# A change to a kernel

A Trainium2 kernel in raw Bass. Each change is traced through the code before it is run; then its result is given, and at the end why.

## The inputs

From the reference program:

~~~python
kernel_name = 'mk_prb_d1_jaxref_r4_3f738c'
~~~

The reference program's inputs, by name, type and shape:

~~~text
L0_attn_hidden_states: float32 [2, 1024, 1024]
L0_attn_q_weight: float32 [1024, 1024]
L0_attn_q_scale: float32 [1024]
L0_attn_k_weight: float32 [256, 1024]
L0_attn_k_scale: float32 [256]
L0_attn_v_weight: float32 [256, 1024]
L0_attn_v_scale: float32 [256]
L0_attn_o_weight: float32 [1024, 1024]
L0_attn_o_scale: float32 [1024]
L0_ffn_gate_w: int32 [1024, 3584]
L0_ffn_gate_z: int32 [8, 3584]
L0_ffn_gate_s: float32 [8, 3584]
L0_ffn_up_w: int32 [1024, 3584]
L0_ffn_up_z: int32 [8, 3584]
L0_ffn_up_s: float32 [8, 3584]
L0_ffn_down_w: int32 [3584, 1024]
L0_ffn_down_z: int32 [28, 1024]
L0_ffn_down_s: float32 [28, 1024]
~~~

## The kernel

This version passes the check below. Parts that the changes do not touch are left out, as marked.

~~~python
import concourse.bass as bass
from concourse import mybir
from contextlib import ExitStack
P = 128
T, H = 2048, 1024
S = 1024
KT = H // P
I = 3584
IT = I // P
PAIRS = IT // 2
D = 32
FQ, FK = 8, 2
NC = T // 512
NX = T // P
EPS = 1e-5
FMAX = 3.4028234663852886e38
XS = 256.0
QB = 4096.0
MU = 16384.0
UNITS, STEPS = 32, 512
LEAD = 27
PIECES = 6 * IT
HALVES = 2
RING = 4
FLOOR = 2.0 ** -60
RMAX = bass.bass_isa.ReduceOp.max
def round_of(u, kt):
    return 8 * u + kt
def duo_of(u, j, hp):
    return 8 * u + 2 * j + hp
GU_VISITS = 8 * IT
DN_VISITS = 2 * 2 * IT
HALF_VISITS = GU_VISITS + DN_VISITS
TURNS = (1, 2)
def gu_visit(hf, t, g):
    return HALF_VISITS * hf + 16 * (t // 2) + 2 * g + t % 2
def dn_visit(hf, oh, it, s):
    return HALF_VISITS * hf + GU_VISITS + 2 * IT * oh + 2 * it + s
DN_BLOCKS = 2 * (IT // 4)
HALF_BLOCKS = IT + DN_BLOCKS
def gu_block(hf, t):
    return HALF_BLOCKS * hf + t
def dn_block(hf, oh, q):
    return HALF_BLOCKS * hf + IT + (IT // 4) * oh + q
def block_visit(k):
    hf, j = k // HALF_BLOCKS, k % HALF_BLOCKS
    if j < IT:
        return gu_visit(hf, j, KT - 1)
    oh, q = (j - IT) // (IT // 4), (j - IT) % (IT // 4)
    return dn_visit(hf, oh, 4 * q + 3, 1)
class Tally:
    def __init__(self, sem):
        self.sem, self.base, self.n = sem, 0, 0
    def inc(self, ins):
        self.n += 1
        return ins.then_inc(self.sem, 1)
    def value(self):
        return self.base + self.n
    def enter(self, start, i, per):
        self.base, self.n = start + i * per, 0
    def leave(self, total):
        self.base, self.n = 0, total
def layer_kernel(nc, x, wq, sq, wk, sk, wv, sv, wo, so, gw, gz, gs, uw, uz, us, dw, dz, ds, out, zscr, wscr, yscr, kscr, vscr, rscr):
    f32, f16, i32 = mybir.dt.float32, mybir.dt.float16, mybir.dt.int32
    ALU = mybir.AluOpType
    ACT = mybir.ActivationFunctionType
    AX = mybir.AxisListType.X
    add, sub, mult, amin, amax, iseq = ALU.add, ALU.subtract, ALU.mult, ALU.min, ALU.max, ALU.is_equal
    ctx = ExitStack()
    with ctx:
        def sb(name, shape, dt=f32):
            return ctx.enter_context(nc.sbuf_tensor(name, shape, dt))
        def sem(name):
            return ctx.enter_context(nc.semaphore(name))
# ... lines 75 to 77 left out
        zone_b = zone[:, 64 * 256:139 * 256]
        def view(zone, kb, words, dt=f32):
            v = zone[:, kb * 256:kb * 256 + words]
            return v if dt == f32 else v.bitcast(dt)
        xs = view(zone_a, 0, 16384).rearrange("p (n c) -> p n c", n=NX)
        znat = view(zone_b, 12, 3072, i32)[0:IT, :]
        zf16 = view(zone_b, 24, 1536, f16)[0:IT, :]
        bn = view(zone_b, 30, NX * 12).rearrange("p (n c) -> p n c", n=NX)
# ... lines 86 to 92 left out
        rv2 = view(zone_b, 64, 1024).rearrange("p (n c) -> p n c", n=2)
        fin = view(zone_b, 68, 512, i32)
        qz = view(zone_a, 0, 16384, f16).rearrange("p (g h c) -> p g h c", g=16, h=2)
        vz = view(zone_b, 0, 4096).rearrange("p (g k d) -> p g k d", g=16, k=8)
        kz = view(zone_b, 16, 4096, f16).rearrange("p (n h c) -> p n h c", n=4, h=2)
        prob = view(zone_b, 0, 8192).rearrange("p (n c) -> p n c", n=8)
        qst = view(zone_b, 32, 3072, f16).rearrange("p (n h c) -> p n h c", n=3, h=4)
        kst = view(zone_b, 44, 1024, f16).rearrange("p (n c) -> p n c", n=2)
        vst = view(zone_b, 48, 512).rearrange("p (n k d) -> p n k d", n=2, k=8)
        num = view(zone_b, 56, 1024).rearrange("p (n c) -> p n c", n=2)
        den = view(zone_b, 60, 1024).rearrange("p (n c) -> p n c", n=2)
        duo = [view(zone_b, kb, 1024) for kb in (52, 64, 68)]
        wst = view(zone_b, 72, 512, i32)
        zone_d = zone_b[:, 74 * 256:75 * 256]
        mxs = zone_d[:, 0:64].rearrange("p (n h c) -> p n h c", n=2, h=2)
        mhl = zone_d[:, 64:80].bitcast(f16)
        ones = zone_d[:, 80:112]
        dcp = zone_d[:, 112:144].rearrange("p (n c) -> p n c", n=2)
        woT = view(zone_b, 32, 4096, f16).rearrange("p (k c) -> p k c", k=KT)
        woraw = view(zone_b, 48, 2048).rearrange("p (n c) -> p n c", n=2)
        wosg = view(zone_b, 64, 1024, f16).rearrange("p (n c) -> p n c", n=2)
        yo2 = view(zone_b, 64, 1024).rearrange("p (n c) -> p n c", n=2)
        fino = view(zone_b, 68, 1024, i32).rearrange("p (n c) -> p n c", n=2)
        ro = view(zone_b, 0, 2048).rearrange("p (n c) -> p n c", n=4)
        snat_g = view(zone_b, 0, 1024)[0:IT, :].rearrange("t (g c) -> t g c", g=KT)
# ... lines 118 to 122 left out
        def x_half(hf):
            return xT[:, hf].rearrange("p h k t -> p (h k t)").bitcast(f32)
        def sums(hf, oh):
            return x_half(hf)[:, 4096 * oh:4096 * oh + 4096].rearrange("p (o c) -> p o c", o=4)
        def rows(hf, n):
            if hf == 0:
                return view(zone, 96 + 8 * (n % 2), 2048).rearrange("p (b c) -> p b c", b=4)
            return x_half(0)[:, 2048 * n:2048 * n + 2048].rearrange("p (b c) -> p b c", b=4)
        id32 = sb("id32", [P, P])
        id16 = sb("id16", [P, P], f16)
        zone_c = sb("zone_c", [P, 736])
        zst = zone_c[:, 0:512].bitcast(f16).rearrange("p (n c) -> p n c", n=2)
        mrow = zone_c[:, 512:640].bitcast(f16).rearrange("p (n c) -> p n c", n=2)
        tab = zone_c[:, 0:IT * 16].rearrange("p (t m g) -> p t m g", t=IT, m=2)
# ... lines 137 to 139 left out
        def cols(a, n):
            return sm[:, a:a + n]
# ... lines 142 to 149 left out
        dinv = view(zone_b, 14, 224).rearrange("p (t o) -> p t o", t=IT)
        few = view(zone_b, 15, 448, i32)
        flo = view(zone_b, 17, 64)
        own = view(zone_b, 18, 64)
        ps = ctx.enter_context(nc.psum_tensor("ps", [P, 8, 512], f32))
        def bank16(b):
            return ps[:, b, :].bitcast(f16)
        names = """x_in0 x_in1 x_in2 x_in3 w_in0 w_in1 par_in snat_in znat_in z_out ident sgn_done abs_done wT_pe wT_out
            stat_ok std_ok norm_ok xc_ok xp_ok h_ok l_ok xh_pe xl_pe xh_out xl_out snat_pe z_ok pmx_ok pmr_ok
            cm_ok cmr_ok fac_ok chain
            qkv_pe y_ok r_ok h2_ok lq_ok vr_ok v_pe v_out
            kv_out q_in0 q_in1 q_in2 m_in0 m_in1 m_in2 k_in0 k_in1 v_in0 v_in1 const_ok
            s_pe max_ok mhl_ok m_pe mrow_ok st_pe exp_ok pv_pe dn_pe sum_ok ev_ok evd_ok
            dc_in0 dc_in1 rc_ok rs_out rb_in0 rb_in1 mu_ok oh_ok ol_ok
            piece_in sub_ok wz_out0 wz_out1 wgu_in0 wgu_in1 wd_in evb_ok
            wo_in0 wo_in1 wosgn_ok woabs_ok woT_pe woT_out co_ok o_pe yo_ok ro_ok acc_ok
            y_out0 y_out1 y_out2 y_out3 wr_in0 wr_in1 wr_in2 wr_in3
            first_pe second_pe act_ok dve_ok hi_ok lo_ok add_ok y_in0 y_in1 y_in2 y_in3 xr_in0 xr_in1 turn_pe turn_ok out_ok""".split()
        s = {n: sem(n) for n in names}
        WSRC = [(wq, i * P) for i in range(FQ)] + [(wk, i * P) for i in range(FK)] + [(wv, i * P) for i in range(FK)]
        NW = len(WSRC)
        QKV = [10, 11] + list(range(10))
        block = ctx.enter_context(nc.Block())
        @block.sync
        def _(sp):
            w_sem = [s["w_in0"], s["w_in1"]]
            def load_x(bt):
                for i in range(4 * bt, 4 * bt + 4):
                    b, r0 = i // 8, (i % 8) * P
                    sp.dma_start(xs[:, i, :], x[b, r0:r0 + P, :]).then_inc(s[f"x_in{bt}"], 16)
            def load_w(k):
                if k >= 2:
                    sp.wait_ge(s["sgn_done"], k - 1)
                    sp.wait_ge(s["abs_done"], k - 1)
                src, w0 = WSRC[k]
                sp.dma_start(wraw[:, k % 2, :], src[w0:w0 + P, :]).then_inc(w_sem[k % 2], 16)
            load_x(0)
            load_w(0)
# ... lines 188 to 206 left out
            def load_q(u):
                g, c0, buf = u // 2, 512 * (u % 2), u % 3
                for part, to in ((0, 0), (1, 32), (0, 64)):
                    for h in range(4):
                        sp.dma_start(qst[to:to + 32, buf, h, :], qz[32 * h:32 * h + 32, g, part, c0:c0 + 512]
                                     ).then_inc(s[f"q_in{buf}"], 16)
            def load_k(g):
                for part, to in ((0, 0), (0, 32), (1, 64)):
                    sp.dma_start(kst[to:to + 32, g % 2, :], kscr[g // 4, part, 32 * (g % 4):32 * (g % 4) + 32, :]
                                 ).then_inc(s[f"k_in{g % 2}"], 16)
            def load_v(g):
                sp.dma_start(vst[:, g % 2, :, :].rearrange("p k d -> p (k d)"), vscr[g, :, :]).then_inc(s[f"v_in{g % 2}"], 16)
            def load_m(u):
                sp.wait_ge(s["mrow_ok"], u + 1)
                for part in range(2):
                    sp.dma_start(qst[96 + part:97 + part, u % 3, :, :].rearrange("a h (q c) -> a (h q) c", q=4),
                                 mrow[16 * part:16 * part + 16, u % 2, :]).then_inc(s[f"m_in{u % 3}"], 16)
            def store_kv(b):
                sp.dma_start(kscr[2 * b:2 * b + 2].rearrange("n h p c -> p n h c"), kz[:, 2 * b:2 * b + 2, :, :]
                             ).then_inc(s["kv_out"], 16)
                sp.dma_start(vscr[8 * b:8 * b + 8].rearrange("g p c -> p g c"),
                             vz[:, 8 * b:8 * b + 8, :, :].rearrange("p g k d -> p g (k d)")).then_inc(s["kv_out"], 16)
            def compact_sums(u):
                sp.wait_ge(s["evd_ok"], u + 1)
                for h in range(4):
                    sp.dma_start(dcp[32 * h:32 * h + 32, u % 2, :],
                                 den[32 * h:32 * h + 1, u % 2, :].rearrange("a (j i) -> a j i", i=16)
                                 ).then_inc(s[f"dc_in{u % 2}"], 16)
            def store_inverse(u):
                sp.wait_ge(s["rc_ok"], u + 1)
                sp.dma_start(rscr[u, :].rearrange("(p i) -> p i", i=16), dcp[:, u % 2, :]).then_inc(s["rs_out"], 16)
            def spread_inverse(u):
                sp.wait_ge(s["rs_out"], 16 * (u + 1))
                for h in range(4):
                    sp.dma_start(den[32 * h:32 * h + 32, u % 2, :], rscr[u, 512 * h:512 * h + 512].partition_broadcast(32)
                                 ).then_inc(s[f"rb_in{u % 2}"], 16)
# ... lines 243 to 251 left out
            load_v(0)
            load_q(2)
            load_k(1)
            sp.wait_ge(s["lq_ok"], 40 + 1)
            sp.wait_ge(s["h2_ok"], 40)
            sp.wait_ge(s["v_out"], 8)
            store_kv(1)
            load_m(0)
            def load_piece(p):
                t, m, j = p // 6, p % 6 // 2, p % 2
                if m < 2:
                    src = (gw, uw)[m].rearrange("(g p) i -> p g i", p=P)[:, 4 * j:4 * j + 4, t * P:(t + 1) * P]
                    dst = wst.rearrange("p (g c) -> p g c", g=4)
                else:
                    src, dst = dw[t * P:(t + 1) * P, j * 512:(j + 1) * 512], wst
                sp.dma_start(dst, src).then_inc(s["piece_in"], 16)
                sp.dma_start(zst[:, j, :], zscr[t, m, j * 512:(j + 1) * 512].partition_broadcast(P)
                             ).then_inc(s["piece_in"], 16)
            def store_piece(p):
                t, m, j = p // 6, p % 6 // 2, p % 2
                sp.dma_start(wscr[t, m, :, j * 512:(j + 1) * 512], zst[:, j, :]).then_inc(s[f"wz_out{j}"], 16)
            def next_piece(p):
                sp.wait_ge(s["sub_ok"], p + 1)
                if p + 1 < PIECES:
                    if p >= 1:
                        sp.wait_ge(s[f"wz_out{(p + 1) % 2}"], 16 * ((p + 1) // 2))
                    load_piece(p + 1)
                store_piece(p)
            sp.wait_ge(s["z_out"], 16)
            load_piece(0)
            for e in range(STEPS):
                u, k = e // 16, e % 16
                if e % 3 == 0 and e // 3 < PIECES:
                    next_piece(e // 3)
                if u % 2 == 0 and k == 2 and u + 2 < UNITS:
                    if u:
                        sp.wait_ge(s["pv_pe"], round_of(u, 0))
                    load_v(u // 2 + 1)
                if k == 5 and u:
                    compact_sums(u - 1)
                if k == 7 and u + 1 < UNITS:
                    load_m(u + 1)
                if k == 11 and u:
                    store_inverse(u - 1)
                if k == 13 and u:
                    spread_inverse(u - 1)
                if k == 14 and u + 3 < UNITS:
                    sp.wait_ge(s["st_pe"], 16 * u + 16)
                    load_q(u + 3)
                    if u % 2 == 1:
                        if u == 11:
                            sp.wait_ge(s["kv_out"], 64)
                        load_k(u // 2 + 2)
            compact_sums(UNITS - 1)
            sp.wait_ge(s["pv_pe"], 8 * UNITS)
            sp.wait_ge(s["dn_pe"], 4 * UNITS)
            sp.wait_ge(s["sub_ok"], PIECES)
            sp.dma_start(snat_g, gs.rearrange("g (t c) -> t g c", c=P)).then_inc(s["snat_in"], 16)
            sp.dma_start(snat_u, us.rearrange("g (t c) -> t g c", c=P)).then_inc(s["snat_in"], 16)
            sp.dma_start(snat_d, ds).then_inc(s["snat_in"], 16)
            wo_sem = [s["wo_in0"], s["wo_in1"]]
            for i in range(FQ):
                if i == 2:
                    store_inverse(UNITS - 1)
                    spread_inverse(UNITS - 1)
                if i >= 2:
                    sp.wait_ge(s["wosgn_ok"], i - 1)
                    sp.wait_ge(s["woabs_ok"], i - 1)
                sp.dma_start(woraw[:, i % 2, :], wo[i * P:(i + 1) * P, :]).then_inc(wo_sem[i % 2], 16)
            def load_block(k):
                hf, j, buf = k // HALF_BLOCKS, k % HALF_BLOCKS, k % RING
                if j < IT:
                    src = wscr[j, 0:2, :, :].rearrange("m p c -> p m c")
                    dst = ring[:, buf, :].rearrange("p (m c) -> p m c", m=2)
                else:
                    oh, q = (j - IT) // (IT // 4), (j - IT) % (IT // 4)
                    src = wscr[4 * q:4 * q + 4, 2, :, 512 * oh:512 * oh + 512].rearrange("t p c -> p t c")
                    dst = ring[:, buf, :].rearrange("p (t c) -> p t c", t=4)
                if k >= RING:
                    sp.wait_ge(s["second_pe"], block_visit(k - RING) + 1)
                sp.dma_start(dst, src).then_inc(s[f"wr_in{buf}"], 16)
            def store_y(ot, m0, b):
                for s2 in range(2):
                    sp.wait_ge(s["acc_ok"], m0 + s2 + 3)
                    sp.nop(nofuse=True)
                    sp.dma_start(yscr[bass.ds(ot, 1), :, b * S + s2 * 512:b * S + s2 * 512 + 512].rearrange("a p c -> p (a c)"),
                                 ro[:, 2 * b + s2, :]).then_inc(s[f"y_out{2 * b + s2}"], 16)
            def load_sums(hf, oh):
                src = yscr[4 * oh:4 * oh + 4, :, hf * S:(hf + 1) * S].rearrange("o p c -> p o c")
                sp.dma_start(sums(hf, oh), src).then_inc(s[f"y_in{2 * hf + oh}"], 16)
            def rows_of(of, hf, n):
                oh, th = n // 2, n % 2
                return of[hf, 512 * th:512 * th + 512, 512 * oh:512 * oh + 512].rearrange("(b p) c -> p b c", p=P)
            def load_rows(hf, n):
                sp.dma_start(rows(hf, n), rows_of(x, hf, n)).then_inc(s[f"xr_in{n % 2}"], 16)
            def store_rows(hf, n):
                sp.wait_ge(s["turn_ok"], 4 * (4 * hf + n) + 4)
                sp.dma_start(rows_of(out, hf, n), rows(hf, n)).then_inc(s["out_ok"], 16)
            for j in range(2):
                sp.wait_ge(s[f"wz_out{j}"], 16 * (PIECES // 2))
            sp.wait_ge(s["woT_pe"], FQ)
            sp.wait_ge(s["woabs_ok"], FQ)
            load_block(0)
            load_block(1)
            for b in range(2):
                if b == 1:
                    sp.wait_ge(s["ol_ok"], UNITS)
                    load_block(2)
                    load_block(3)
# ... lines 361 to 372 left out
            def turn_rows(j, n):
                sp.wait_ge(s["second_pe"], dn_visit(0, 1, IT - 1, 1) + 1)
                load_rows(0, n)
                load_rows(0, n + 1)
                load_block(gu_block(1, 2 * j + 2))
                load_block(gu_block(1, 2 * j + 3))
                store_rows(0, n)
                store_rows(0, n + 1)
                sp.wait_ge(s["out_ok"], 16 * (n + 2))
# ... lines 382 to 395 left out
        def _(pool):
# ... lines 397 to 414 left out
            def add_pair(u, j, hp):
                n, e = duo_of(u, j, hp), 16 * u + 4 * j + hp
                pool.wait_ge(s["exp_ok"], e + 3)
                if n >= 3:
                    pool.wait_ge(s["dn_pe"], (n - 3) // 2 + 1)
                nc.gpsimd.tensor_tensor(duo[n % 3], prob[:, e % 8, :], prob[:, (e + 2) % 8, :], add).then_inc(s["sum_ok"], 1)
            def divide(u):
                pool.wait_ge(s[f"rb_in{u % 2}"], 64 * (u // 2 + 1))
                nc.gpsimd.tensor_tensor(num[:, u % 2, :], num[:, u % 2, :], den[:, u % 2, :], mult).then_inc(s["mu_ok"], 1)
            def tail_of(u):
                pool.wait_ge(s["oh_ok"], u + 1)
                c0 = 512 * (u % 2)
                nc.gpsimd.tensor_tensor(qz[:, u // 2, 1, c0:c0 + 512], num[:, u % 2, :], qz[:, u // 2, 0, c0:c0 + 512], sub
                                        ).then_inc(s["ol_ok"], 1)
            for u in range(UNITS):
                if u >= 2:
                    divide(u - 2)
                for j in range(4):
                    for hp in range(2):
                        add_pair(u, j, hp)
                    if u >= 2 and j == 0:
                        tail_of(u - 2)
            for u in range(UNITS - 2, UNITS):
                divide(u)
                tail_of(u)
            pool.wait_ge(s["pmx_ok"], 1)
            nc.gpsimd.partition_all_reduce(pmr, pmx, P, RMAX).then_inc(s["pmr_ok"], 1)
            pool.wait_ge(s["pmx_ok"], 2)
            nc.gpsimd.partition_all_reduce(pmr2, pmx2, P, RMAX).then_inc(s["pmr_ok"], 1)
            for j in range(4):
                pool.wait_ge(s[f"y_out{j}"], 16 * FQ + 16)
            def split_hidden(hf, t):
                n = IT * hf + t
                pool.wait_ge(s["dve_ok"], gu_visit(hf, t, KT - 1) + 1)
                nc.gpsimd.tensor_copy(hT[:, t, 0, :], sil[:, t % 2, :]).then_inc(s["hi_ok"], 1)
                pool.wait_ge(s["hi_ok"], n + 1)
                nc.gpsimd.tensor_tensor(hT[:, t, 1, :], sil[:, t % 2, :], hT[:, t, 0, :], sub).then_inc(s["lo_ok"], 1)
            def add_attention(hf, oh, s2):
                pool.wait_ge(s["act_ok"], dn_visit(hf, oh, IT - 1, s2) + 1)
                pool.wait_ge(s[f"y_in{2 * hf + oh}"], 16)
                to = sums(hf, oh)[:, 2 * s2, :]
                nc.gpsimd.tensor_tensor(to, to, sil[:, s2, :], add).then_inc(s["add_ok"], 1)
            for hf in range(HALVES):
                for t in range(IT):
                    if hf == 1 and t == 24:
                        pool.wait_ge(s["out_ok"], 16 * 4)
                    split_hidden(hf, t)
# ... lines 462 to 465 left out
        def _(act):
            A = nc.scalar.activation
            w_sem = [s["w_in0"], s["w_in1"]]
            def evac_x(i):
                act.wait_ge(s["xh_pe"], i + 1)
                A(xT[:, i // 8, 0, :, (i % 8) * P:(i % 8 + 1) * P], bank16(2 + 2 * (i % 2)).rearrange("p (k c) -> p k c", k=KT),
                  ACT.Copy).then_inc(s["xh_out"], 1)
                act.wait_ge(s["xl_pe"], i + 1)
                A(xT[:, i // 8, 1, :, (i % 8) * P:(i % 8 + 1) * P], bank16(3 + 2 * (i % 2)).rearrange("p (k c) -> p k c", k=KT),
                  ACT.Copy).then_inc(s["xl_out"], 1)
            def signs(bt):
                for k in range(3 * bt, 3 * bt + 3):
                    act.wait_ge(w_sem[k % 2], 16 * (k // 2 + 1))
                    if k >= 1:
                        act.wait_ge(s["wT_pe"], k)
                    A(wsg, wraw[:, k % 2, :], ACT.Sign).then_inc(s["sgn_done"], 1)
            def deviation(bt):
                act.wait_ge(s["stat_ok"], bt + 1)
                A(sd_, ve, ACT.Sqrt).then_inc(s["std_ok"], 1)
            signs(0)
            deviation(0)
            for bt in range(4):
                if bt + 1 < 4:
                    signs(bt + 1)
                for i in range(4 * bt, 4 * bt + 4):
                    if i % 4 == 2 and bt + 1 < 4:
                        deviation(bt + 1)
                    act.wait_ge(s["xc_ok" if i % 4 < 2 else "xp_ok"], 2 * bt + i % 2 + 1)
# ... lines 494 to 503 left out
            def act_qkv(b2, s2):
                c = 2 * b2 + s2
                for p in range(12):
                    f = QKV[p]
                    act.wait_ge(s["qkv_pe"], 12 * c + p + 1)
                    act.wait_ge(s["r_ok"], 12 * c + p + 1)
                    A(y2[:, p % 2, :], ps[:, p % 6, :], ACT.Copy, scale=cc[:, f:f + 1]).then_inc(s["y_ok"], 1)
                    if p >= 3:
                        head(c, b2, s2, p - 1)
                head(c, b2, s2, 11)
            def head(c, b2, s2, p):
                f = QKV[p]
                act.wait_ge(s["r_ok"], 12 * c + p + 3)
                src, k = (r2[:, p % 2, :], 0 if f < 8 else 1)
                if f < 8:
                    dst = qz[:, bass.ds(b2 * 8 + f, 1), 0, s2 * 512:(s2 + 1) * 512].rearrange("p a c -> p (a c)")
                else:
                    dst = kz[:, bass.ds(b2 * 2 + (f - 8), 1), 0, s2 * 512:(s2 + 1) * 512].rearrange("p a c -> p (a c)")
                act.nop(nofuse=True)
                A(dst, src, ACT.Copy, scale=fac[:, k:k + 1]).then_inc(s["h2_ok"], 1)
            with act.Fori(0, 2) as b2:
                act_qkv(b2, 0)
                act_qkv(b2, 1)
            def exp_step(e):
                act.wait_ge(s["st_pe"], e + 1)
                if e >= 8:
                    u, kt = (e - 8) // 16, (e - 8) % 16 // 2
                    act.wait_ge(s["pv_pe"], round_of(u, kt) + 1)
                    act.wait_ge(s["sum_ok"], duo_of(u, kt // 2, e % 2) + 1)
                A(prob[:, e % 8, :].rearrange("p (a c) -> p a c", a=2), ps[:, 2 + 2 * (e % 2):4 + 2 * (e % 2), :],
                  ACT.Exp, scale=gam[:, 0:1]).then_inc(s["exp_ok"], 1)
            def evacuate_values(u):
                act.wait_ge(s["pv_pe"], round_of(u, 7) + 1)
                if u >= 2:
                    act.wait_ge(s["ol_ok"], u - 1)
                A(num[:, u % 2, :], ps[:, 6, :], ACT.Copy).then_inc(s["ev_ok"], 1)
            def evacuate_sums(u):
                act.wait_ge(s["dn_pe"], 4 * u + 4)
                if u >= 2:
                    act.wait_ge(s["mu_ok"], u - 1)
                A(den[:, u % 2, :], ps[:, 7, :], ACT.Copy).then_inc(s["evd_ok"], 1)
            def head_of(u):
                act.wait_ge(s["mu_ok"], u + 1)
                c0 = 512 * (u % 2)
                A(qz[:, u // 2, 0, c0:c0 + 512], num[:, u % 2, :], ACT.Copy).then_inc(s["oh_ok"], 1)
            act.wait_ge(s["kv_out"], 64)
            exp_step(0)
            exp_step(1)
            for e in range(STEPS):
                u, k = e // 16, e % 16
                if e + 2 < STEPS:
                    exp_step(e + 2)
                if k == 0 and u:
                    evacuate_values(u - 1)
                if k == 4 and u:
                    evacuate_sums(u - 1)
                if k == 8 and u >= 2:
                    head_of(u - 2)
            evacuate_values(UNITS - 1)
            evacuate_sums(UNITS - 1)
            head_of(UNITS - 2)
            wo_sem = [s["wo_in0"], s["wo_in1"]]
            for i in range(FQ):
                if i == 4:
                    head_of(UNITS - 1)
                act.wait_ge(wo_sem[i % 2], 16 * (i // 2 + 1))
                if i >= 2:
                    act.wait_ge(s["woT_pe"], i - 1)
                A(wosg[:, i % 2, :], woraw[:, i % 2, :], ACT.Sign).then_inc(s["wosgn_ok"], 1)
            act.wait_ge(s["co_ok"], 1)
            act.sem_inc(s["yo_ok"], 2)
            def act_oproj(ot, m0):
                for s2 in range(2):
                    act.wait_ge(s["o_pe"], m0 + s2 + 1)
                    act.wait_ge(s["acc_ok"], m0 + s2 + 1)
                    act.nop(nofuse=True)
                    A(yo2[:, s2, :], ps[:, s2, :], ACT.Copy,
                      scale=cc[:, bass.ds(ot + 12, 1)]).then_inc(s["yo_ok"], 1)
# ... lines 582 to 585 left out
            def act_gate(hf, t, g):
# ... lines 587 to 591 left out
                else:
                    if IT * hf + t >= 2:
                        act.wait_ge(s["lo_ok"], IT * hf + t - 1)
                    if t < 2 and hf == 1:
                        act.wait_ge(s["add_ok"], 4)
                    A(sil[:, s2, :].rearrange("p (a c) -> p a c", a=2), pair, ACT.Silu,
                      scale=tab[:, t, 0, g:g + 1]).then_inc(s["act_ok"], 1)
            def act_down(hf, oh, it, s2):
                o = 4 * oh + 2 * s2
                pair = ps[:, 4 * s2:4 * s2 + 2, :]
                act.wait_ge(s["first_pe"], dn_visit(hf, oh, it, s2) + 1)
                if it < IT - 1:
                    A(pair, pair, ACT.Copy, scale=dtab[:, it, o:o + 1]).then_inc(s["act_ok"], 1)
                else:
                    act.wait_ge(s["lo_ok"], IT * (hf + 1))
                    if oh:
                        act.wait_ge(s["add_ok"], 4 * hf + s2 + 1)
                    A(sil[:, s2, :].rearrange("p (a c) -> p a c", a=2), pair, ACT.Copy,
                      scale=dtab[:, it, o:o + 1]).then_inc(s["act_ok"], 1)
# ... lines 611 to 620 left out
        def _(dve):
            V = nc.vector
            ch = Tally(s["chain"])
            def settle():
                dve.wait_ge(s["chain"], ch.value())
            w_sem = [s["w_in0"], s["w_in1"]]
            def weights(bt):
                for k in range(3 * bt, 3 * bt + 3):
                    dve.wait_ge(w_sem[k % 2], 16 * (k // 2 + 1))
                    V.tensor_reduce(ssum[:, k:k + 1], wraw[:, k % 2, :], AX, add,
                                    apply_absolute_value=True).then_inc(s["abs_done"], 1)
                    dve.wait_ge(s["wT_pe"], k + 1)
                    V.tensor_copy(wT[:, :, k * P:(k + 1) * P],
                                  bank16(k % 2).rearrange("p (k c) -> p k c", k=KT)).then_inc(s["wT_out"], 1)
# ... lines 635 to 671 left out
            def row_tails(tiles):
                for i in tiles:
                    dve.wait_ge(s["h_ok"], i + 1)
                    if i >= 2:
                        dve.wait_ge(s["xl_pe"], i - 1)
                    V.scalar_tensor_tensor(lst[:, i % 2, :], xs[:, i, :], fl[:, i:i + 1], hst[:, i % 2, :],
                                           mult, sub).then_inc(s["l_ok"], 1)
            weights(0)
            statistics(0)
# ... lines 681 to 693 left out
            def channel_scales(a, b):
                ch.inc(V.tensor_scalar(cc[:, a:b], ssum[:, a:b], 1.0 / H, 1e-8, mult, amax))
                settle()
                ch.inc(V.tensor_tensor(cc[:, a:b], cc[:, a:b], spar[:, a:b], mult))
                settle()
                ch.inc(V.tensor_scalar(cc[:, a:b], cc[:, a:b], FMAX, -FMAX, amin, amax))
                settle()
# ... lines 701 to 717 left out
            def guard(y, r, f):
                ch.inc(V.tensor_scalar(r, y, 1e6, -1e6, amin, amax))
                ch.inc(V.tensor_scalar(f, y, 0.0, 0.0, mult, iseq))
                settle()
                dve.nop(nofuse=True)
                return V.copy_predicated(r, f, y)
# ... lines 724 to 726 left out
            def dve_qkv(b2, s2):
                c = 2 * b2 + s2
                for p in range(12):
                    dve.wait_ge(s["y_ok"], 12 * c + p + 7)
                    dve.wait_ge(s["r_ok"], 12 * c + p + 2)
                    if p >= 2:
                        dve.wait_ge(s["lq_ok"], 10 * c + max(p - 3, 0) + 1)
                    dst = rv2[:, p, :] if p < 2 else r2[:, p % 2, :]
                    guard(y2[:, p % 2, :], dst, fin).then_inc(s["r_ok"], 1)
                    if p < 2:
                        dve.wait_ge(s["r_ok"], 12 * c + p + 3)
                        V.tensor_scalar(dst, dst, fac[:, 2:3], None, mult).then_inc(s["vr_ok"], 1)
                    if p >= 3:
                        tail(c, b2, s2, p - 1)
                    if p == 7:
                        for fv in range(2):
                            dve.wait_ge(s["v_pe"], 2 * c + fv + 1)
                            src = ps[:, 6 + fv, :].rearrange("p (t g d) -> p g t d", t=4, g=4)
                            to = vz[:, bass.ds(b2 * 8 + fv * 4, 4), 4 * s2:4 * s2 + 4, :]
                            dve.nop(nofuse=True)
                            V.tensor_copy(to, src).then_inc(s["v_out"], 1)
                tail(c, b2, s2, 11)
            def tail(c, b2, s2, p):
                f = QKV[p]
                dve.wait_ge(s["h2_ok"], 10 * c + p - 1)
                k = 0 if f < 8 else 1
                z, f0 = (qz, b2 * 8 + f) if f < 8 else (kz, b2 * 2 + (f - 8))
                hd = z[:, bass.ds(f0, 1), 0, s2 * 512:(s2 + 1) * 512].rearrange("p a c -> p (a c)")
                to = z[:, bass.ds(f0, 1), 1, s2 * 512:(s2 + 1) * 512].rearrange("p a c -> p (a c)")
                V.scalar_tensor_tensor(to, r2[:, p % 2, :], fac[:, k:k + 1], hd, mult, sub).then_inc(s["lq_ok"], 1)
            with dve.Fori(0, 2) as b2:
                ch.enter(ch0, b2, 48)
# ... lines 759 to 762 left out
            def row_max(i):
                u = i // 16
                if i % 16 == 0 and u >= 2:
                    dve.wait_ge(s["mhl_ok"], u - 1)
                for half in range(2):
                    dve.wait_ge(s["s_pe"], 2 * i + half + 1)
                    V.tensor_reduce(mxs[:, u % 2, half, i % 16:i % 16 + 1], ps[:, half, :], AX, amax).then_inc(s["max_ok"], 1)
            def split_max(u):
                dve.wait_ge(s["max_ok"], 32 * u + 32)
                m = mxs[:, u % 2, 0, :]
                ch.inc(V.tensor_tensor(m, m, mxs[:, u % 2, 1, :], amax))
                settle()
                ch.inc(V.tensor_scalar(mhl[:, 0:16], m, -1.0 / MU, None, mult))
                settle()
                V.scalar_tensor_tensor(mhl[:, 16:32], m, -1.0 / MU, mhl[:, 0:16], mult, sub).then_inc(s["mhl_ok"], 1)
            def copy_rows(u):
                dve.wait_ge(s["m_pe"], u + 1)
                V.tensor_copy(mrow[0:32, u % 2, :], ps[0:32, 7, 0:64].bitcast(f16)).then_inc(s["mrow_ok"], 1)
            def dequantise(p):
                dve.wait_ge(s["piece_in"], 32 * (p + 1))
                V.tensor_tensor(zst[:, p % 2, :], wst, zst[:, p % 2, :], sub).then_inc(s["sub_ok"], 1)
            def invert(u):
                dve.wait_ge(s[f"dc_in{u % 2}"], 64 * (u // 2 + 1))
                V.reciprocal(dcp[:, u % 2, :], dcp[:, u % 2, :]).then_inc(s["rc_ok"], 1)
            for i in range(LEAD):
                row_max(i)
                if i == 15:
                    split_max(0)
                if i == 17:
                    copy_rows(0)
            for e in range(STEPS):
                u, k = e // 16, e % 16
                if e + LEAD < STEPS:
                    row_max(e + LEAD)
                if k == 4 and u + 1 < UNITS:
                    split_max(u + 1)
                if k == 6 + 1 and u + 1 < UNITS:
                    copy_rows(u + 1)
                if k == 10 and u:
                    invert(u - 1)
                if e % 3 == 0 and e // 3 < PIECES:
                    dequantise(e // 3)
            wo_sem = [s["wo_in0"], s["wo_in1"]]
            def output_magnitude(i):
                dve.wait_ge(wo_sem[i % 2], 16 * (i // 2 + 1))
                V.tensor_reduce(ssum[:, 12 + i:13 + i], woraw[:, i % 2, :], AX, add,
                                apply_absolute_value=True).then_inc(s["woabs_ok"], 1)
            invert(UNITS - 1)
            for i in range(2):
                output_magnitude(i)
            for i in range(FQ):
# ... lines 814 to 824 left out
            for j in range(2):
                dve.wait_ge(s[f"wz_out{j}"], 16 * (PIECES // 2))
            ch.inc(V.tensor_scalar(tab.rearrange("p t m g -> p m g t"),
                                   ps[:, 6, 0:448].rearrange("p (m g t) -> p m g t", m=2, g=KT), 1.0 / XS, None, mult))
# ... lines 829 to 834 left out
            def limited(table, sizes, wide, mask):
                ch.inc(V.scalar_tensor_tensor(sizes, table, -1.0, table, mult, amax))
                settle()
                ch.inc(V.tensor_tensor(mask, sizes, wide, ALU.is_lt))
                settle()
                dve.nop(nofuse=True)
                ch.inc(V.copy_predicated(table, mask, wide))
                settle()
# ... lines 843 to 882 left out
            def dve_oproj(ot, m0, b):
                for s2 in range(2):
                    dve.wait_ge(s["yo_ok"], m0 + s2 + 3)
                    dve.wait_ge(s[f"y_out{2 * b + s2}"], ot * 16 + 16)
                    dve.wait_ge(s["acc_ok"], m0 + s2 + 1)
                    guard(yo2[:, s2, :], ro[:, 2 * b + s2, :], fino[:, s2, :]).then_inc(s["acc_ok"], 1)
# ... lines 889 to 894 left out
            def dve_up(hf, t, g):
                v, s2 = gu_visit(hf, t, g), t % 2
                pair = ps[:, 4 * s2 + 2:4 * s2 + 4, :]
                dve.wait_ge(s["second_pe"], v + 1)
                if g < KT - 1:
                    V.tensor_scalar(pair, pair, tab[:, t, 1, g:g + 1], None, mult).then_inc(s["dve_ok"], 1)
                else:
                    dve.wait_ge(s["act_ok"], v + 1)
                    h = sil[:, s2, :].rearrange("p (a c) -> p a c", a=2)
                    V.scalar_tensor_tensor(h, pair, tab[:, t, 1, g:g + 1], h, mult, mult).then_inc(s["dve_ok"], 1)
            def dve_down(hf, oh, it, s2):
                o = 4 * oh + 2 * s2 + 1
                pair = ps[:, 4 * s2 + 2:4 * s2 + 4, :]
                dve.wait_ge(s["second_pe"], dn_visit(hf, oh, it, s2) + 1)
                if it < IT - 1:
                    V.tensor_scalar(pair, pair, dtab[:, it, o:o + 1], None, mult).then_inc(s["dve_ok"], 1)
                else:
                    dve.wait_ge(s[f"y_in{2 * hf + oh}"], 16)
                    to = sums(hf, oh)[:, 2 * s2 + 1, :].rearrange("p (a c) -> p a c", a=2)
                    V.scalar_tensor_tensor(to, pair, dtab[:, it, o:o + 1], to, mult, add).then_inc(s["dve_ok"], 1)
            def dve_turn(hf, n, s2):
                m, th = 4 * hf + n, n % 2
                dve.wait_ge(s[f"xr_in{n % 2}"], 16 * (n // 2 + 1) if hf == 0 else 16 * 4)
                for b in range(4):
                    i = 8 * hf + 4 * th + b
                    dve.wait_ge(s["turn_pe"], 4 * m + b + 1)
                    V.scalar_tensor_tensor(rows(hf, n)[:, b, :], ps[:, 4 * s2 + b, :], mark[:, i:i + 1], rows(hf, n)[:, b, :],
                                           add, add).then_inc(s["turn_ok"], 1)
# ... lines 923 to 937 left out
        def _(pe):
            MM = nc.tensor.matmul
            TR = nc.tensor.transpose
            pe.wait_ge(s["ident"], 4)
            def weight_transposes(bt):
                for k in range(3 * bt, 3 * bt + 3):
                    pe.wait_ge(s["sgn_done"], k + 1)
                    if k >= 2:
                        pe.wait_ge(s["wT_out"], k - 1)
                    for t in range(KT):
                        last = TR(bank16(k % 2)[:, t * P:(t + 1) * P], wsg[:, t * P:(t + 1) * P], id16[:])
                    last.then_inc(s["wT_pe"], 1)
# ... lines 950 to 967 left out
            def pe_qkv(b2, s2):
                c = 2 * b2 + s2
                for p in range(12):
                    f = QKV[p]
                    pe.wait_ge(s["y_ok"], 12 * c + p + 1)
                    for kt in range(KT):
                        for part in range(2):
                            at = (part * KT + kt) * S + s2 * 512
                            last = MM(ps[:, p % 6, :], wT[:, kt, f * P:(f + 1) * P],
                                      xflat[:, bass.ds(b2 * (2 * KT * S) + at, 512)],
                                      start=(kt == 0 and part == 0), stop=(kt == KT - 1 and part == 1))
                    last.then_inc(s["qkv_pe"], 1)
                    if p == 5:
# ... lines 981 to 988 left out
            def row_scores(i, half):
                u = i // 16
                if i % 16 == 0 and half == 0:
                    pe.wait_ge(s[f"q_in{u % 3}"], 192 * (u // 3 + 1))
                    if u % 2 == 0:
                        pe.wait_ge(s[f"k_in{u // 2 % 2}"], 48 * (u // 4 + 1))
                if i:
                    pe.wait_ge(s["max_ok"], 2 * (i - 1) + half + 1)
                MM(ps[:, half, :], qst[0:96, u % 3, i % 16 // 4, i % 4 * P:(i % 4 + 1) * P],
                   kst[0:96, u // 2 % 2, half * 512:(half + 1) * 512], start=True, stop=True).then_inc(s["s_pe"], 1)
            def maxima_rows(u):
                pe.wait_ge(s["mhl_ok"], u + 1)
                if u >= 2:
                    pe.wait_ge(s["evd_ok"], u - 1)
                TR(ps[0:32, 7, 0:64].bitcast(f16), mhl[:, 0:32], id16[:]).then_inc(s["m_pe"], 1)
            def key_scores(e):
                u, kt, hp = e // 16, e % 16 // 2, e % 2
                if e % 16 == 0:
                    pe.wait_ge(s[f"m_in{u % 3}"], 32 * (u // 3 + 1))
                if e >= 2:
                    pe.wait_ge(s["exp_ok"], e - 1)
                for a in range(2):
                    last = MM(ps[:, 2 + 2 * (e % 2) + a, :], kst[0:98, u // 2 % 2, kt * P:(kt + 1) * P],
                              qst[0:98, u % 3, 2 * hp + a, :], start=True, stop=True)
                last.then_inc(s["st_pe"], 1)
            def values(u, kt):
                pe.wait_ge(s["exp_ok"], 16 * u + 2 * kt + 2)
                if kt == 0:
                    if u % 2 == 0:
                        pe.wait_ge(s[f"v_in{u // 2 % 2}"], 16 * (u // 4 + 1))
                    if u:
                        pe.wait_ge(s["ev_ok"], u)
                for h in range(4):
                    last = MM(ps[32 * h:32 * h + 32, 6, :], vst[:, u // 2 % 2, kt, :],
                              prob[:, (2 * kt + h // 2) % 8, h % 2 * 512:(h % 2 + 1) * 512], start=(kt == 0), stop=(kt == 7))
                last.then_inc(s["pv_pe"], 1)
            def pair_sums(u, j):
                n = duo_of(u, j, 0)
                pe.wait_ge(s["sum_ok"], n + 2)
                if j == 0:
                    pe.wait_ge(s["mrow_ok"], min(u + 2, UNITS))
                    if u:
                        pe.wait_ge(s["evd_ok"], u)
                for h in range(4):
                    last = MM(ps[32 * h:32 * h + 32, 7, :], ones, duo[(n + h // 2) % 3][:, h % 2 * 512:(h % 2 + 1) * 512],
                              start=(j == 0), stop=(j == 3))
                last.then_inc(s["dn_pe"], 1)
            pe.wait_ge(s["y_ok"], 12 * NC + 6)
            pe.wait_ge(s["v_out"], 2 * NC)
            for i in range(LEAD):
                for half in range(2):
                    row_scores(i, half)
                if i == 17:
                    maxima_rows(0)
                if i == 21:
                    pe.wait_ge(s["const_ok"], 2)
                    key_scores(0)
                    key_scores(1)
            for e in range(STEPS):
                u, k = e // 16, e % 16
                if e + LEAD < STEPS:
                    row_scores(e + LEAD, 0)
                if e + 2 < STEPS:
                    key_scores(e + 2)
                if e + LEAD < STEPS:
                    row_scores(e + LEAD, 1)
                if e % 4 == 0 and e >= 4:
                    t = e - 4
                    values(t // 16, t % 16 // 2)
                    values(t // 16, t % 16 // 2 + 1)
                    if e >= 8:
                        t = e - 8
                        pair_sums(t // 16, t % 16 // 4)
                elif k == 6 and u + 1 < UNITS:
                    maxima_rows(u + 1)
            values(UNITS - 1, 6)
            values(UNITS - 1, 7)
            pair_sums(UNITS - 1, 2)
            pair_sums(UNITS - 1, 3)
            pe.wait_ge(s["ev_ok"], UNITS)
            pe.wait_ge(s["evd_ok"], UNITS)
            pe.wait_ge(s["snat_in"], 48)
            for m, nat in enumerate((snat_g, snat_u)):
                for g in range(KT):
                    TR(ps[:, 6, m * 224 + g * IT:m * 224 + (g + 1) * IT], nat[:, g, :], id32[0:IT, 0:IT])
            for o in range(FQ):
                last = TR(ps[:, 7, o * IT:(o + 1) * IT], snat_d[:, o * P:(o + 1) * P], id32[0:IT, 0:IT])
            last.then_inc(s["snat_pe"], 1)
# ... lines 1077 to 1084 left out
            def pe_oproj(ot, m0, b):
                for s2 in range(2):
                    pe.wait_ge(s["yo_ok"], m0 + s2 + 1)
                    pe.nop(nofuse=True)
                    for kt in range(KT):
                        for part in range(2):
                            last = MM(ps[:, s2, :], woT[:, kt, bass.ts(ot, P)],
                                      qz[:, 8 * b + kt, part, s2 * 512:(s2 + 1) * 512],
                                      start=(kt == 0 and part == 0), stop=(kt == KT - 1 and part == 1))
                    last.then_inc(s["o_pe"], 1)
            for b in range(2):
                pe.wait_ge(s["ol_ok"], UNITS // 2 * (b + 1))
                with pe.Fori(0, FQ) as ot:
                    pe_oproj(ot, ot * 2 + 16 * b, b)
            def pe_gate_up(hf, t, g):
# ... lines 1100 to 1102 left out
                for m, freed, done in ((0, "act_ok", "first_pe"), (1, "dve_ok", "second_pe")):
                    if v >= 2:
                        pe.wait_ge(s[freed], v - 1)
                    for c in range(2):
                        for part in range(2):
                            last = MM(ps[:, 4 * s2 + 2 * m + c, :], ring[:, buf, m * H + g * P:m * H + (g + 1) * P],
                                      xT[:, hf, part, g, c * 512:(c + 1) * 512],
                                      start=(g == 0 and part == 0), stop=(part == 1), skip_group_check=(g > 0))
                    last.then_inc(s[done], 1)
            def pe_down(hf, oh, it, s2):
# ... lines 1113 to 1117 left out
                for m, freed, done in ((0, "act_ok", "first_pe"), (1, "dve_ok", "second_pe")):
                    pe.wait_ge(s[freed], v - 1)
                    o = 2 * s2 + m
                    for c in range(2):
                        for part in range(2):
                            last = MM(ps[:, 4 * s2 + 2 * m + c, :],
                                      ring[:, k % RING, (it % 4) * 512 + o * P:(it % 4) * 512 + (o + 1) * P],
                                      hT[:, it, part, c * 512:(c + 1) * 512],
                                      start=(it == 0 and part == 0), stop=(part == 1), skip_group_check=(it > 0))
                    last.then_inc(s[done], 1)
            def pe_turn(hf, n, s2, visits):
                oh, th = n // 2, n % 2
                pe.wait_ge(s["act_ok"], visits)
                pe.wait_ge(s["dve_ok"], visits)
                pe.wait_ge(s["add_ok"], 4 * hf + 2 * oh + 2)
                if hf == 1 and n >= 2:
                    pe.wait_ge(s["turn_ok"], 4 * (4 + n - 1))
                for b in range(4):
                    c0 = (4 * th + b) * P
                    for o in range(4):
                        last = TR(ps[:, 4 * s2 + b, o * P:(o + 1) * P], sums(hf, oh)[:, o, c0:c0 + P], id32[:])
                    last.then_inc(s["turn_pe"], 1)
# ... lines 1140 to 1157 left out
_INS = ['L0_attn_hidden_states', 'L0_attn_q_weight', 'L0_attn_q_scale', 'L0_attn_k_weight', 'L0_attn_k_scale',
# ... lines 1159 to 1161 left out
def kernel(**inputs):
# ... lines 1163 to 1168 left out
    for name in _INS:
        a = _np.ascontiguousarray(inputs[name])
        arrays[f"in_{name}_dram"] = a
        args.append(nc.dram_tensor(f"in_{name}_dram", a.shape, _mybir.dt.from_np(a.dtype), kind="ExternalInput").ap())
    args.append(nc.dram_tensor("out_0_dram", (2, 1024, 1024), _mybir.dt.float32, kind="ExternalOutput").ap())
    args.append(nc.dram_tensor("zero_points", (28, 3, 1024), _mybir.dt.float16, kind="Internal").ap())
    args.append(nc.dram_tensor("dequantised", (28, 3, 128, 1024), _mybir.dt.float16, kind="Internal").ap())
    args_kv = [nc.dram_tensor("keys", (4, 2, 128, 1024), _mybir.dt.float16, kind="Internal").ap(),
               nc.dram_tensor("values", (16, 128, 256), _mybir.dt.float32, kind="Internal").ap(),
               nc.dram_tensor("inverse_sums", (32, 2048), _mybir.dt.float32, kind="Internal").ap()]
    args.append(nc.dram_tensor("attention", (8, 128, 2048), _mybir.dt.float32, kind="Internal").ap())
# ... lines 1180 to 1183 left out
~~~

## The check

Each version is built for the chip and then run in the instruction-level simulator with its race detector on. The run must end, and the outputs must be finite and agree with the reference within bounds. A version can fail by a data race, a semaphore race, a deadlock, NaN or inf, wrong values, a read of memory that it has not written, or a refusal by the build. The simulator fills memory that was never written with NaN and refuses most reads of bytes that still belong to an earlier tile.

## Change 1, to the kernel above

~~~diff
--- before.py
+++ after.py
@@ -18,7 +18,7 @@
 QB = 4096.0
 MU = 16384.0
 UNITS, STEPS = 32, 512
-LEAD = 27
+LEAD = 25
 PIECES = 6 * IT
 HALVES = 2
 RING = 4
@@ -102,7 +102,7 @@
         num = view(zone_b, 56, 1024).rearrange("p (n c) -> p n c", n=2)
         den = view(zone_b, 60, 1024).rearrange("p (n c) -> p n c", n=2)
         duo = [view(zone_b, kb, 1024) for kb in (52, 64, 68)]
-        wst = view(zone_b, 72, 512, i32)
+        wst = [view(zone_b, kb, 512, i32) for kb in (50, 72)]
         zone_d = zone_b[:, 74 * 256:75 * 256]
         mxs = zone_d[:, 0:64].rearrange("p (n h c) -> p n h c", n=2, h=2)
         mhl = zone_d[:, 64:80].bitcast(f16)
@@ -261,39 +261,37 @@
                 t, m, j = p // 6, p % 6 // 2, p % 2
                 if m < 2:
                     src = (gw, uw)[m].rearrange("(g p) i -> p g i", p=P)[:, 4 * j:4 * j + 4, t * P:(t + 1) * P]
-                    dst = wst.rearrange("p (g c) -> p g c", g=4)
+                    dst = wst[j].rearrange("p (g c) -> p g c", g=4)
                 else:
-                    src, dst = dw[t * P:(t + 1) * P, j * 512:(j + 1) * 512], wst
+                    src, dst = dw[t * P:(t + 1) * P, j * 512:(j + 1) * 512], wst[j]
                 sp.dma_start(dst, src).then_inc(s["piece_in"], 16)
                 sp.dma_start(zst[:, j, :], zscr[t, m, j * 512:(j + 1) * 512].partition_broadcast(P)
                              ).then_inc(s["piece_in"], 16)
             def store_piece(p):
                 t, m, j = p // 6, p % 6 // 2, p % 2
                 sp.dma_start(wscr[t, m, :, j * 512:(j + 1) * 512], zst[:, j, :]).then_inc(s[f"wz_out{j}"], 16)
-            def next_piece(p):
-                sp.wait_ge(s["sub_ok"], p + 1)
-                if p + 1 < PIECES:
-                    if p >= 1:
-                        sp.wait_ge(s[f"wz_out{(p + 1) % 2}"], 16 * ((p + 1) // 2))
-                    load_piece(p + 1)
-                store_piece(p)
             sp.wait_ge(s["z_out"], 16)
             load_piece(0)
+            load_piece(1)
             for e in range(STEPS):
                 u, k = e // 16, e % 16
                 if e % 3 == 0 and e // 3 < PIECES:
-                    next_piece(e // 3)
+                    sp.wait_ge(s["sub_ok"], e // 3 + 1)
+                    store_piece(e // 3)
+                if e % 3 == 2 and e // 3 + 2 < PIECES:
+                    sp.wait_ge(s[f"wz_out{e // 3 % 2}"], 16 * (e // 6 + 1))
+                    load_piece(e // 3 + 2)
                 if u % 2 == 0 and k == 2 and u + 2 < UNITS:
                     if u:
                         sp.wait_ge(s["pv_pe"], round_of(u, 0))
                     load_v(u // 2 + 1)
-                if k == 5 and u:
+                if k == 7 and u:
                     compact_sums(u - 1)
-                if k == 7 and u + 1 < UNITS:
+                if k == 8 and u + 1 < UNITS:
                     load_m(u + 1)
-                if k == 11 and u:
+                if k == 13 and u:
                     store_inverse(u - 1)
-                if k == 13 and u:
+                if k == 15 and u:
                     spread_inverse(u - 1)
                 if k == 14 and u + 3 < UNITS:
                     sp.wait_ge(s["st_pe"], 16 * u + 16)
@@ -432,7 +430,7 @@
                 for j in range(4):
                     for hp in range(2):
                         add_pair(u, j, hp)
-                    if u >= 2 and j == 0:
+                    if u >= 2 and j == 2:
                         tail_of(u - 2)
             for u in range(UNITS - 2, UNITS):
                 divide(u)
@@ -555,9 +553,9 @@
                     exp_step(e + 2)
                 if k == 0 and u:
                     evacuate_values(u - 1)
-                if k == 4 and u:
+                if k == 5 and u:
                     evacuate_sums(u - 1)
-                if k == 8 and u >= 2:
+                if k == 7 and u >= 2:
                     head_of(u - 2)
             evacuate_values(UNITS - 1)
             evacuate_sums(UNITS - 1)
@@ -780,7 +778,7 @@
                 V.tensor_copy(mrow[0:32, u % 2, :], ps[0:32, 7, 0:64].bitcast(f16)).then_inc(s["mrow_ok"], 1)
             def dequantise(p):
                 dve.wait_ge(s["piece_in"], 32 * (p + 1))
-                V.tensor_tensor(zst[:, p % 2, :], wst, zst[:, p % 2, :], sub).then_inc(s["sub_ok"], 1)
+                V.tensor_tensor(zst[:, p % 2, :], wst[p % 2], zst[:, p % 2, :], sub).then_inc(s["sub_ok"], 1)
             def invert(u):
                 dve.wait_ge(s[f"dc_in{u % 2}"], 64 * (u // 2 + 1))
                 V.reciprocal(dcp[:, u % 2, :], dcp[:, u % 2, :]).then_inc(s["rc_ok"], 1)
@@ -794,11 +792,11 @@
                 u, k = e // 16, e % 16
                 if e + LEAD < STEPS:
                     row_max(e + LEAD)
-                if k == 4 and u + 1 < UNITS:
+                if k == 6 and u + 1 < UNITS:
                     split_max(u + 1)
-                if k == 6 + 1 and u + 1 < UNITS:
+                if k == 7 and u + 1 < UNITS:
                     copy_rows(u + 1)
-                if k == 10 and u:
+                if k == 12 and u:
                     invert(u - 1)
                 if e % 3 == 0 and e // 3 < PIECES:
                     dequantise(e // 3)
@@ -1052,16 +1050,15 @@
                     key_scores(e + 2)
                 if e + LEAD < STEPS:
                     row_scores(e + LEAD, 1)
-                if e % 4 == 0 and e >= 4:
+                if e % 4 == 2:
+                    values(u, k // 2 - 1)
+                elif e % 4 == 0 and e >= 4:
                     t = e - 4
-                    values(t // 16, t % 16 // 2)
                     values(t // 16, t % 16 // 2 + 1)
                     if e >= 8:
-                        t = e - 8
-                        pair_sums(t // 16, t % 16 // 4)
-                elif k == 6 and u + 1 < UNITS:
+                        pair_sums((e - 8) // 16, (e - 8) % 16 // 4)
+                elif k == 7 and u + 1 < UNITS:
                     maxima_rows(u + 1)
-            values(UNITS - 1, 6)
             values(UNITS - 1, 7)
             pair_sums(UNITS - 1, 2)
             pair_sums(UNITS - 1, 3)
~~~

### Trace

1. Hunks in order.
- `LEAD` 27 to 25: row-score lead on PE and DVE.
- `wst` becomes two 512-word views at zone_b KiB 50 and 72.
- `load_piece` fills `wst[j]`; `next_piece` is removed; two loads precede the loop; stores run at e%3==0, loads of p+2 at e%3==2. Semaphores: `piece_in`, `sub_ok`, `wz_out0/1`.
- SP: compact, load_m, store_inverse and spread_inverse move to k=7, 8, 13, 15.
- Pool: `tail_of` moves to j==2.
- ACT: `evacuate_sums` to k=5, `head_of` to k=7.
- DVE: `dequantise` reads `wst[p % 2]`; `split_max` to k=6, `invert` to k=12.
- PE: even `values` at e%4==2, odd at e%4==0; `maxima_rows` at k=7.

2. LEAD. `split_max(u+1)` waits `max_ok` >= 32(u+1)+32, so rows through 16u+31. At e=16u+6, `row_max(e + LEAD)` is row 16u+31, issued just before. Exactly enough. For u=0, e=6, row 31. The prologue has 25 rows and still reaches i=15, 17 and 21. `mhl` is rewritten by split_max(u+1) only after `copy_rows(u)` waited `m_pe`, so that closes.

3. Space of `wst[0]`. KiB 50 to 52. `vst` has 512 words at 48, ending at 50; `duo[0]` starts at 52; `qst` is 32 to 44, `kst` 44 to 48. No printed view of this phase overlaps. Earlier tenant: `wT` is in a left-out line, but SP waits `lq_ok` 41, `h2_ok` 40, `v_out` 8 and then `mrow_ok` 1 before the loads. The later tenant `woraw[0]` (48 to 52) is loaded after `sp.wait_ge(s["sub_ok"], PIECES)`. Closed.

4. Slot reuse in the new loads. At e=3p+2, `wz_out{p%2}` must reach 16*(p//2+1), which is all the stores of that parity through p. First: e=2, p=0, wait 16, load 2. Middle: e=242, p=80, wait `wz_out0` >= 656, load 82. Last: p+2=167, so p=165, e=497, wait `wz_out1` >= 1328. The store of p was behind `sub_ok` p+1, so DVE has also finished reading `wst[p%2]`. Both `zst` and `wst` slots are free when refilled.

5. Counting on `piece_in`. Each `load_piece` issues two DMAs, each `.then_inc(s["piece_in"], 16)`, so 32 per piece. `dequantise(p)` waits `piece_in` >= 32*(p+1). In the earlier version `next_piece(p)` first executed `sp.wait_ge(s["sub_ok"], p + 1)` and only then `load_piece(p + 1)`; the DVE had passed its wait for piece p before any increment of piece p+1 could exist. Does the new order keep that?

6. It now reads `load_piece(0)` then `load_piece(1)` with no wait between. Four DMAs, total 64, are in flight on one semaphore, while `dequantise(0)` waits for 32. Sixteen from the weights of piece 0, sixteen from the weights of piece 1 meet it, with zero points of piece 0 still on the way. The Trainium skill's DMA page says completion is not FIFO per issuing engine, and warns that two DMAs in flight sharing one semaphore can fill each other's count, asking for one semaphore per in-flight slot. Thus issue from the same SP queue gives no order.

7. Is there another line that orders piece 0 before piece 1? `z_out` is waited before both; the `wz_out` waits begin only at e=2; DVE has only the `piece_in` wait before its `tensor_tensor` reads `wst[0]` and `zst[:, 0, :]`. Nothing closes it. The state recurs: at e=2 SP issues load 2 after the completion of store 0, but `dequantise(1)` at e=3 may not yet have passed its wait for 64. Then pieces 1 and 2 are both outstanding, and increments of piece 2 can complete the 64. This repeats up to the last pair, 166 and 167.

8. Contrast on other semaphores: `q_in{buf}`, `k_in`, `dc_in` and `rb_in` are split by slot; `kv_out` is waited for its full 64; `rs_out` is waited after each store. `piece_in` alone now has a partial wait with a later load outstanding.

9. Values on PE. k=2, 6, 10, 14 give kt=0, 2, 4, 6; the e%4==0 branch gives kt=1, 3, 5, and 7 at the next unit's k=0. At e=508 it is kt=5, at e=510 kt=6, and the tail adds 7. For kt=0 at k=2, `ev_ok` u comes from ACT at k=0, whose `pv_pe` was met at PE's k=0. No gap and no cycle.

10. Bank 7. `pair_sums(u-1, 3)` runs at e=16u+4; ACT evacuates at k=5; `maxima_rows(u+1)` at k=7 waits `evd_ok` >= u; `copy_rows` follows; `pair_sums(u, 0)` at k=8 waits `mrow_ok` u+2. k=7 has e%4==3, so the elif is reached. ACT at k=5 first executes exp_step(16u+7), whose key_scores PE issued at e=16u+5. Ordered.

11. Inverse chain. compact(u-1) at SP k=7 waits `evd_ok` u (ACT k=5); invert on DVE at k=12; store at 13; spread at 15. SP's k=14 wait `st_pe` 16u+16 is met by PE at e=16u+13 and needs no later SP step: the pool's `divide(u-1)` belongs to unit u+1. `head_of(u-2)` at ACT k=7 needs `mu_ok` u-1 from the pool's start of unit u; `tail_of(u-2)` after j==2 finds `oh_ok`. ACT's exp_step(16u+9) needs duo (u,0,1), which the pool adds before that tail. No deadlock there.

12. Weighing. Slots, banks and the moved steps hold. The fault is the `piece_in` wait of `dequantise(0)`: with both initial pieces issued unwaited, different sets of increments can satisfy 32, on every schedule as a matter of ordering. The unordered DMA write against the DVE read is its consequence, so the semaphore race is expected to be reported first, with a plain data race as the second reading.

Verdict before the run: it fails with a semaphore race (chance of passing: 5 in 100).

### Result

The version failed with a semaphore race.

~~~text
SemaphoreRace: DVE (I-8813) waits for semaphore $175 piece_in >= 32, which can be met by SP (I-168) (incremented it to 16), SP (I-169) (incremented it to 32) and also by SP (I-170) (incremented it to 48), SP (I-171) (incremented it to 64): on hardware the wait may pass after either.
~~~

## Trying a fix

Steps 5 to 7 found this fault: DVE I-8813 is `dequantise(0)` waiting for 32; I-168 and I-169 are piece 0's loads, I-170 and I-171 piece 1's. A repair that keeps the two loads ahead can give each parity its own count, covering step 7's recurrence too.

~~~diff
--- before.py
+++ after.py
@@ -162,5 +162,5 @@
             s_pe max_ok mhl_ok m_pe mrow_ok st_pe exp_ok pv_pe dn_pe sum_ok ev_ok evd_ok
             dc_in0 dc_in1 rc_ok rs_out rb_in0 rb_in1 mu_ok oh_ok ol_ok
-            piece_in sub_ok wz_out0 wz_out1 wgu_in0 wgu_in1 wd_in evb_ok
+            piece_in0 piece_in1 sub_ok wz_out0 wz_out1 wgu_in0 wgu_in1 wd_in evb_ok
             wo_in0 wo_in1 wosgn_ok woabs_ok woT_pe woT_out co_ok o_pe yo_ok ro_ok acc_ok
             y_out0 y_out1 y_out2 y_out3 wr_in0 wr_in1 wr_in2 wr_in3
@@ -265,7 +265,7 @@
                 else:
                     src, dst = dw[t * P:(t + 1) * P, j * 512:(j + 1) * 512], wst[j]
-                sp.dma_start(dst, src).then_inc(s["piece_in"], 16)
+                sp.dma_start(dst, src).then_inc(s[f"piece_in{j}"], 16)
                 sp.dma_start(zst[:, j, :], zscr[t, m, j * 512:(j + 1) * 512].partition_broadcast(P)
-                             ).then_inc(s["piece_in"], 16)
+                             ).then_inc(s[f"piece_in{j}"], 16)
             def store_piece(p):
                 t, m, j = p // 6, p % 6 // 2, p % 2
@@ -778,5 +778,5 @@
                 V.tensor_copy(mrow[0:32, u % 2, :], ps[0:32, 7, 0:64].bitcast(f16)).then_inc(s["mrow_ok"], 1)
             def dequantise(p):
-                dve.wait_ge(s["piece_in"], 32 * (p + 1))
+                dve.wait_ge(s[f"piece_in{p % 2}"], 32 * (p // 2 + 1))
                 V.tensor_tensor(zst[:, p % 2, :], wst[p % 2], zst[:, p % 2, :], sub).then_inc(s["sub_ok"], 1)
             def invert(u):
~~~

Each parity's count reaches 32 * (p // 2 + 1) only from pieces through p. Piece p+2 is loaded after `wz_out{p % 2}`, hence after `sub_ok` p+1 and the DVE wait, so no uncounted increment can stand in. The count ends at 32 * 84 per parity. One more semaphore is taken. The remaining risk is a fault in the moved steps or in the left-out tenants of KiB 50, hidden so far. Chance of passing: 88 in 100.

The patched version passed the check.

The pass confirms that a count per parity lets both loads stay ahead, and that no hidden fault in the moved steps shows in the simulator; the patched version was not run on a chip. The patch cures the fault and adds no wait. A count per parity is not the only order that would do: one `piece_in` that `dequantise(p)` waits for up to the loads of piece p + 1 would count every load issued by then, but it would hold piece p back for the next load; that form was not run. It gives up one more semaphore and no overlap, and no printed line shows another place to mend. The three hunks were run together, so none is proven alone.

## Why change 1 failed

The deciding rule is on the Trainium skill's DMA page: two DMAs in flight that share a semaphore can fill each other's count. Before the change, `next_piece(p)` waited `sub_ok` >= p + 1 ahead of `load_piece(p + 1)`, and that wait kept a single piece outstanding.

A chip would be harmed: DVE could read `wst[0]` or `zst[:, 0, :]` before its data landed, as that page observed stale data on trn2.

The trace in hindsight. The trace's verdict was right, by the true cause. Steps 5 and 6 decided it, and step 7 correctly adds that the hazard recurs at later pieces; the message shows the first wait alone.

Recounted, 656 at e=242 and 1328 at e=497 in step 4 hold, as do row 31 at e=6 in step 2 and `woraw[0]` at KiB 48 to 52 in step 3.

Step 3 names `wT`, whose line is left out. The patched version keeps the lead of 25, both `wst` views and the moved steps, so its pass settles the doubts of steps 2, 3, 4, 9, 10 and 11 in the simulator.

To carry over. When a change loads a second buffer ahead, check whether the DMAs of both buffers count on one semaphore that is waited for at a partial total; if nothing orders the later load's increments after that wait, or after the increments that it counts, the count no longer says which load has landed.
